# A change to a kernel

A Trainium2 kernel in raw Bass. Each change is traced through the code before it is run; then its result is given, and at the end why.

## The inputs

The reference program's inputs, by name, type and shape:

~~~text
x: float32 [12500, 256]
src: int32 [212500]
dst: int32 [212500]
L0_gnn_W: float32 [8, 256, 32]
L0_gnn_a_src: float32 [8, 32, 1]
L0_gnn_a_dst: float32 [8, 32, 1]
L0_ffn_Wr: float32 [256, 8]
L0_ffn_br: float32 [8]
L0_ffn_W1: float32 [8, 256, 256]
L0_ffn_b1: float32 [8, 256]
L0_ffn_g1: float32 [8, 256]
L0_ffn_be1: float32 [8, 256]
L0_ffn_m1: float32 [8, 256]
L0_ffn_v1: float32 [8, 256]
L0_ffn_W2: float32 [8, 256, 256]
L0_ffn_b2: float32 [8, 256]
L0_ffn_g2: float32 [8, 256]
L0_ffn_be2: float32 [8, 256]
L0_ffn_m2: float32 [8, 256]
L0_ffn_v2: float32 [8, 256]
L0_ffn_Wo: float32 [8, 256, 256]
L0_ffn_bo: float32 [8, 256]
L1_gnn_weight: float32 [512, 256]
L1_gnn_bias: float32 [256]
L1_ffn_gate_w: float32 [256, 8]
L1_ffn_gate_b: float32 [8]
L1_ffn_w1: float32 [8, 256, 1024]
L1_ffn_b1: float32 [8, 1024]
L1_ffn_w2: float32 [8, 1024, 256]
L1_ffn_b2: float32 [8, 256]
~~~

## The kernel

This version passes the check below. Parts that the changes do not touch are left out, as marked.

~~~python
import math
from contextlib import ExitStack
import concourse.bass as bass
from concourse import mybir
FP32 = mybir.dt.float32
BF16 = mybir.dt.bfloat16
F32R = mybir.dt.float32r
I32 = mybir.dt.int32
U32 = mybir.dt.uint32
ALU = mybir.AluOpType
ACT = mybir.ActivationFunctionType
AX = mybir.AxisListType
ADD, SUB, MUL, MAX, MIN = ALU.add, ALU.subtract, ALU.mult, ALU.max, ALU.min
REDUCE_MAX = bass.bass_isa.ReduceOp.max
P = 128
N = 12500
D = 256
KB = D // P
E = 212500
# ... lines 20 to 24 left out
NT = -(-N // P)
TAIL = N - (NT - 1) * P
NP = NT * P
GT = 7
NG = NT // GT
assert NG * GT == NT and NG % 2 == 0
ET = -(-E // P)
ETAIL = E - (ET - 1) * P
RB = -(-ET // P)
PADR = 37
# ... lines 35 to 50 stand in the diff
HUGE = 1e30
NA = D + H
TA = D + 2 * H
# ... lines 54 to 56 left out
TC = 256
CT = TC // P
SLOTS = -(-CAP // TC) * TC
# ... lines 60 to 67 left out
def build(nc, a, out, scratch):
    top = ExitStack()
    with top:
        def sem(ctx, name, pool_dma=False):
            if pool_dma:
                return top.enter_context(nc.semaphore(name))
            one = ctx.enter_context(nc.semaphore(name))
            of_phase.append(one)
            return one
        of_phase = []
        def phase(program, *args):
            with ExitStack() as ctx:
                program(nc, *args, ctx, sem, sbuf, psum)
                with nc.Block() as block:
                    @block.gpsimd
                    def _(gp):
                        for one in of_phase:
                            gp.sem_clear(one)
                of_phase.clear()
        def sbuf(ctx, name, shape, dt=FP32):
            return ctx.enter_context(nc.sbuf_tensor(name, shape, dt))
        def psum(ctx, name, shape=(P, 512), dt=FP32):
            return ctx.enter_context(nc.psum_tensor(name, list(shape), dt))
        k = {}
        k["void"] = scratch["void"]
        k["void_rows"] = iter(range(VOID))
# ... lines 94 to 100 stand in the diff
            k["Wr"] = sbuf(first, "mWr", [P, KB, NX])
            k["bo"] = sbuf(first, "mbo", [NX, D])
# ... lines 103 to 106 left out
            k["corr"] = sbuf(first, "corr", [P, NT, H])
            with ExitStack() as early:
# ... lines 109 to 115 stand in the diff
                phase(overflow, k, scratch)
            phase(attend_mix, a, k, scratch)
        phase(mean_route, a, k, scratch, out)
        phase(experts, a, k, scratch, out)
def first_turn(eng, k, one, count=1):
    for _ in range(count):
        n = next(k["void_rows"])
        eng.dma_start(k["void"][n:n + 1, :], k["ident"][0:1, 0:16]).then_inc(one, 16)
def prepare(nc, a, k, scratch, ctx, sem, sbuf, psum):
    raw = {n: sbuf(ctx, f"raw_{n}", [P, RB, P], I32) for n in ("src", "dst")}
# ... lines 126 to 136 left out
    tiles = sbuf(ctx, "tiles", [P, 2])
    tiles_i = sbuf(ctx, "tiles_i", [P, 2], I32)
    edge_i = sbuf(ctx, "edge_i", [P, 2, P], I32)
    edge = sbuf(ctx, "edge", [P, 2, P])
# ... lines 141 to 145 left out
    mini = sbuf(ctx, "visit_mini", [1, P])
    ends_d = nc.dram_tensor("tile_ends", (2, RB * P), FP32, kind="Internal").ap()
    ps = psum(ctx, "ps_p")
    def s_(name):
        return sem(ctx, "p_" + name)
    padded, loaded, consts, floats, turned = map(s_, ("padded", "loaded", "consts", "floats", "turned"))
    reduced, written, spread, dve, tiles_ok = map(s_, ("reduced", "written", "spread", "dve", "tiles_ok"))
    listed, span_ok = map(s_, ("listed", "span_ok"))
    fetched = [sem(ctx, f"p_fetched{i}", pool_dma=True) for i in range(2)]
    full = RB * P * P
    with nc.Block() as block:
        @block.gpsimd
        def _(gp):
            gp.memset(raw["src"][:, RB - 1, :], 0).then_inc(padded, 1)
            gp.memset(raw["dst"][:, RB - 1, :], NOWHERE).then_inc(padded, 1)
            gp.memset(pad["src"][:, :], 0).then_inc(padded, 1)
            gp.memset(pad["dst"][:, :], NOWHERE).then_inc(padded, 1)
            gp.iota(iota_i[:, :], [[1, RB * P]], base=0, channel_multiplier=0).then_inc(consts, 1)
            gp.iota(node0_i[:, :], [[P - 1, 2]], base=0, channel_multiplier=P).then_inc(consts, 1)
            gp.memset(k["ident"][:, :], 0.0).then_inc(consts, 1)
            gp.wait_ge(consts, 3)
            gp.affine_select(out=k["ident"][:, :], in_=k["ident"][:, :], compare_op=ALU.not_equal, fill=1.0,
                             base=0, pattern=[[-1, P]], channel_multiplier=1).then_inc(consts, 1)
# ... lines 169 to 171 left out
            for i in range(2):
                gp.indirect_dma_start(out=edge_i[:, i, :], out_offset=None,
                                      in_=scratch["dst_p"].rearrange("(r c) -> r c", c=P),
                                      in_offset=bass.IndirectOffsetOnAxis(ap=tiles_i[:, i:i + 1], axis=0)).then_inc(fetched[i], 16)
        @block.sync
        def _(sp):
# ... lines 178 to 188 left out
            for name in ("dst", "src"):
                to = scratch[name + "_p"]
                sp.dma_start(to[0:full].rearrange("(b r c) -> r b c", r=P, c=P), raw[name][:, :, :]).then_inc(listed, 16)
                sp.dma_start(to[full:EROWS * P].rearrange("(r c) -> r c", c=P), pad[name][:, :]).then_inc(listed, 16)
# ... lines 193 to 197 left out
            for i, to in enumerate((lows, highs)):
                sp.dma_start(to[:, :], ends_d[i:i + 1, :].to_broadcast([P, RB * P])).then_inc(spread, 16)
            sp.wait_ge(listed, 64)
        @block.vector
        def _(v):
            n = [0]
            def step(ins):
                n[0] += 1
                ins.then_inc(dve, 1)
                v.wait_ge(dve, n[0])
            v.wait_ge(loaded, 96)
            nc.vector.tensor_copy(dst_f[:, :, :], raw["dst"][:, :, :]).then_inc(floats, 1)
            v.wait_ge(floats, 1)
            nc.vector.tensor_reduce(ends[:, 0, :], dst_f[:, :, :], AX.X, MIN).then_inc(reduced, 1)
            nc.vector.tensor_reduce(ends[:, 1, :], dst_f[:, :, :], AX.X, MAX).then_inc(reduced, 1)
            v.wait_ge(consts, 5)
            step(nc.vector.tensor_copy(tile_no[:, :], iota_i[:, :]))
            step(nc.vector.tensor_copy(k["iota"][:, :], iota_i[:, 0:P]))
# ... lines 216 to 225 left out
            nc.vector.tensor_copy(tiles_i[:, :], tiles[:, :]).then_inc(tiles_ok, 1)
# ... lines 227 to 229 left out
            step(nc.vector.tensor_scalar(in1[:, :, :], edge[:, :, :], node0[:, 1:2], None, ALU.is_le))
            step(nc.vector.tensor_scalar(in2[:, :, :], edge[:, :, :], node0[:, 0:1], None, ALU.is_ge))
            step(nc.vector.tensor_tensor(in1[:, :, :], in1[:, :, :], in2[:, :, :], MUL))
            step(nc.vector.scalar_tensor_tensor(in2[:, 0, :], k["iota"][:, :], -float(P), in1[:, 0, :], ADD, MUL))
            step(nc.vector.scalar_tensor_tensor(in2[:, 1, :], k["iota"][:, :], 1.0, in1[:, 1, :], ADD, MUL))
            step(nc.vector.tensor_reduce(span[:, 0:1], in2[:, 0, :], AX.X, MIN))
            step(nc.vector.tensor_reduce(span[:, 1:2], in2[:, 1, :], AX.X, MAX))
            step(nc.vector.tensor_scalar(span[:, 0:1], span[:, 0:1], float(P), None, ADD))
            nc.vector.scalar_tensor_tensor(span[:, :], tiles[:, :], float(P), span[:, :], MUL, ADD).then_inc(span_ok, 1)
            v.wait_ge(turned, 1)
# ... lines 240 to 246 stand in the diff
        @block.tensor
        def _(pe):
# ... lines 249 to 252 left out
class Batch:
    def __init__(self, g, four, one, half):
        self.g, self.four, self.one, self.half, self.two = g, four, one, half, one % 2
# ... lines 256 to 259 left out
def project_attention(nc, a, k, scratch, ctx, sem, sbuf, psum):
# ... lines 261 to 274 left out
    def s_(name):
        return sem(ctx, "a_" + name)
    w_in, fold, const, stats, aggr, eps, rstd, normed, resid = map(s_, (
        "w_in", "fold", "const", "stats", "aggr", "eps", "rstd", "normed", "resid"))
    turned, xT_ok, prod, h_ok, max_ok, mall, s_out, passed = map(s_, (
        "turned", "xT", "prod", "h_ok", "max", "mall", "s_out", "passed"))
# ... lines 281 to 292 left out
    def rows(dram, g, n=GT):
        return dram[g * (GT * P):g * (GT * P) + n * P, :].rearrange("(t p) f -> p t f", p=P)
    with nc.Block() as block:
        @block.sync
        def _(sp):
            def load(g):
                many = P if g < NG - 1 else TAIL
                sp.dma_start(xg[g % 4][:, 0:GT - 1, :], rows(a["x"], g, GT - 1)).then_inc(x_in[g % 4], 16)
                at = (g * GT + GT - 1) * P
                sp.dma_start(xg[g % 4][0:many, GT - 1, :], a["x"][at:at + many, :]).then_inc(x_in[g % 4], 16)
# ... lines 303 to 329 left out
        def _(v):
# ... lines 331 to 372 left out
            def body(x):
                gp.wait_ge(aggr, x.g * GT + GT)
                hold(gp, passed)
                gp.tensor_scalar(ve[x.two][:, :], mv[x.two][:, :, 1], LN_EPS, None, ADD).then_inc(eps, 1)
                gp.wait_ge(eps, x.g + 1)
                gp.tensor_tensor(rs[x.two][:, :], ve[x.two][:, :], mhalf[:, :], ALU.pow).then_inc(rstd, 1)
# ... lines 379 to 433 left out
def hold(eng, passed):
    eng.sem_inc(passed, 1)
def node_numbers(nc, k, v, node_no, nodes_ok, passed):
    for par in range(2):
        nc.vector.tensor_scalar(node_no[par][:, :], k["iota"][:, :], float((par - 2) * P), None, ADD).then_inc(nodes_ok, 1)
# ... lines 439 to 459 left out
        last = nc.tensor.matmul(out, x[i], y[j], start=n == 0, stop=n == len(steps) - 1)
# ... lines 461 to 463 left out
        self.n, self.half, self.par = n, half, par
# ... lines 465 to 482 left out
    blank = sbuf(ctx, "b_blank", [P, NA])
# ... lines 484 to 491 left out
    one = [sbuf(ctx, f"b_one{i}", [1, 1]) for i in range(4)]
# ... lines 493 to 513 left out
    def s_(name):
        return sem(ctx, "b_" + name)
    w_in, bn_in, bn_T, bn_copied, bn_eps, bn_pow, bn_sub = map(s_, (
        "w_in", "bn_in", "bn_T", "bn_copied", "bn_eps", "bn_pow", "bn_sub"))
    const, exps_in, q_ok, pp_ok, pp_out, blank_ok, blanked = map(s_, (
        "const", "exps_in", "q_ok", "pp_ok", "pp_out", "blank_ok", "blanked"))
# ... lines 520 to 523 left out
    staged, ST_ok, z_ps, z_dv, z_done, dv, passed = map(s_, ("staged", "ST_ok", "z_ps", "z_dv", "z_done", "dv", "passed"))
    W_stage = [s_(f"W_stage{i}") for i in range(2)]
    W_high, W_low = map(s_, ("W_high", "W_low"))
    gathered = [sem(ctx, f"b_gathered{t}", pool_dma=True) for t in range(THIRDS)]
# ... lines 528 to 533 left out
        seen = eng.alloc_register(name)
        eng.reg_mov(seen, 0)
        def tile(n):
            count = eng.value_load(k["visits"][0:1, bass.ds(n + WIN0, 1)], min_val=1, max_val=ET)
            with eng.Fori(0, count) as w:
                window(eng.snap(seen, min_val=0, max_val=NT * ET), n, w)
                eng.reg_add(seen, seen, 1)
# ... lines 541 to 617 left out
            def step(ins):
                c[0] += 1
                ins.then_inc(dv, 1)
                v.wait_ge(dv, c[0])
# ... lines 622 to 633 left out
            step(nc.vector.tensor_scalar(tail[:, :], k["iota"][0:1, :], -float(NT), None, ADD))
# ... lines 635 to 701 left out
                nc.vector.tensor_scalar(hot[0:NT, :], k["iota"][0:NT, :], cc[0:NT, 1:2], cc[0:NT, 0:1], ALU.is_equal, MUL)\
# ... lines 703 to 706 left out
                    step(nc.vector.tensor_scalar(tail[:, :], k["iota"][0:1, :], tot[:, 0:1], float(NT), ALU.is_ge, MUL))
# ... lines 708 to 721 left out
            nc.vector.scalar_tensor_tensor(cand[:, 0:NT], k["iota"][0:1, 0:NT], na[:, :], cand[:, 0:NT], ALU.not_equal, MUL)\
# ... lines 723 to 776 left out
            def load(n):
                W, name, e = stages[n]
                for j in range(2):
                    s.dma_start(staged_w(n)[:, j, :, :], a["L0_ffn_" + name][e + j, :, :].rearrange("(k p) f -> p k f", p=P))\
                        .then_inc(W_stage[n % 2], 16)
# ... lines 782 to 796 left out
def overflow(nc, k, scratch, ctx, sem, sbuf, psum):
    node_i = sbuf(ctx, "o_node_i", [P, 2, NT + 1], I32)
    node = sbuf(ctx, "o_node", [P, 2, NT + 1])
    node_no = sbuf(ctx, "o_nodes", [P, P])
    src = sbuf(ctx, "o_src", [P, OT], I32)
    dst = sbuf(ctx, "o_dst", [P, OT], I32)
    dstb = sbuf(ctx, "o_dstb", [P, OT * P], I32)
    rows_ = sbuf(ctx, "o_rows", [P, OT, TA])
    S = sbuf(ctx, "o_S", [P, OT, P])
    ST = sbuf(ctx, "o_ST", [P, OT, P])
    f = sbuf(ctx, "o_f", [P, OT, 2 * H])
    V = sbuf(ctx, "o_V", [P, OT, NA])
    U = sbuf(ctx, "o_U", [P, NA])
    ps_e = psum(ctx, "o_ps_e")
    ps_acc = psum(ctx, "o_acc")
    def s_(name):
        return sem(ctx, "o_" + name)
    const, nodes_ok, staged, S_ok, E_ok, f_ok, w_ok, V_ok = map(s_, (
        "const", "nodes_ok", "staged", "S_ok", "E_ok", "f_ok", "w_ok", "V_ok"))
    summed, acc_ok, U_ok, kept, passed, node_ok = map(s_, ("summed", "acc_ok", "U_ok", "kept", "passed", "node_ok"))
    fetched = sem(ctx, "o_fetched", pool_dma=True)
    def pieces(eng, name, before, piece, after):
        seen = eng.alloc_register(name)
        eng.reg_mov(seen, 0)
        count = eng.value_load(k["listed"][0:1, P:P + 1], min_val=1, max_val=NT)
# ... lines 822 to 846 left out
            def after(it, n):
                sp.wait_ge(U_ok, it + 2)
                hold(sp, passed)
                sp.dma_start(scratch["over"][bass.ds(n * P, P), :], U[:, :]).then_inc(kept, 16)
                sp.wait_ge(kept, it * 16 + 16)
                hold(sp, passed)
# ... lines 853 to 857 left out
            def piece(r, n, w):
                gp.wait_ge(staged, r * 48 + 48)
                hold(gp, passed)
                for j in range(OT):
                    gp.indirect_dma_start(out=rows_[:, j, :], out_offset=None, in_=scratch["tab_a"],
                                          in_offset=bass.IndirectOffsetOnAxis(ap=src[:, j:j + 1], axis=0)).then_inc(fetched, 16)
# ... lines 864 to 869 left out
            def before(it, n):
                nc.vector.tensor_tensor(node_no[:, :], k["iota"][:, :],
                                        node[:, 0, bass.ds(n, 1)].to_broadcast([P, P]), ADD).then_inc(nodes_ok, 1)
                v.wait_ge(nodes_ok, it + 1)
                hold(v, passed)
# ... lines 875 to 897 left out
            def after(it, n):
                v.wait_ge(acc_ok, it + 1)
                hold(v, passed)
                nc.vector.tensor_copy(U[:, :], ps_acc[:, 0:NA]).then_inc(U_ok, 1)
# ... lines 902 to 906 left out
            def before(it, n):
                pe.wait_ge(U_ok, it + 1)
                hold(pe, passed)
                nc.tensor.matmul(ps_acc[:, 0:NA], k["zeros"][:, 0:P], k["zeros"][:, :], start=True, stop=False)
# ... lines 911 to 922 left out
            def after(it, n):
                nc.tensor.matmul(ps_acc[:, 0:NA], k["zeros"][:, 0:P], k["zeros"][:, :], start=False, stop=True).then_inc(acc_ok, 1)
# ... lines 925 to 930 left out
        self.par, self.side = tile % 2, i % 2
        self.size, self.first = QUARTERS[self.c], STARTS[self.c]
# ... lines 933 to 936 left out
def attend_mix(nc, a, k, scratch, ctx, sem, sbuf, psum):
# ... lines 938 to 942 left out
    pair = range(2)
# ... lines 944 to 946 left out
    S = sbuf(ctx, "m_S", [P, WT, P])
    src = sbuf(ctx, "m_src", [P, WT], I32)
    dst = sbuf(ctx, "m_dst", [P, WT], I32)
    dstb = [sbuf(ctx, f"m_dstb{i}", [P, QUARTERS[i] * P], I32) for i in pair]
    ST = [sbuf(ctx, f"m_ST{i}", [P, QUARTERS[i], P]) for i in pair]
    V = [sbuf(ctx, f"m_V{i}", [P, QUARTERS[i], NA]) for i in pair]
    f = sbuf(ctx, "m_f", [P, big, 2 * H])
    node_no = [sbuf(ctx, f"m_nodes{i}", [P, P]) for i in pair]
# ... lines 955 to 979 left out
    ps_acc = [psum(ctx, f"m_acc{i}") for i in pair]
    def s_(name):
        return sem(ctx, "m_" + name)
    const = s_("const")
    staged = [s_(f"staged{c}") for c in range(4)]
    gathered = [sem(ctx, f"m_gathered{c}", pool_dma=True) for c in range(4)]
    nodes_ok, S_ok, ST_ok, E_ok, f_ok, w_ok, V_ok, summed, U_ok = map(s_, (
        "nodes_ok", "S_ok", "ST_ok", "E_ok", "f_ok", "w_ok", "V_ok", "summed", "U_ok"))
    g_in = [s_(f"g_in{i}") for i in pair]
# ... lines 989 to 992 left out
    wT_ps, wT_ok, bo_ps, acc_ok = map(s_, ("wT_ps", "wT_ok", "bo_ps", "acc_ok"))
    p1_ok, h1_ok, p2_ok, h2_ok, y_ps, y_ok = map(s_, ("p1_ok", "h1_ok", "p2_ok", "h2_ok", "y_ps", "y_ok"))
    x2_out = [s_(f"x2_out{i}") for i in pair]
    passed, filled = map(s_, ("passed", "filled"))
# ... lines 997 to 1006 left out
    last = Group(Q - 1, (Q - 1) // 2, 0)
    def rows(dram, q):
        return dram[bass.ds(q.n * T2, T2), :].rearrange("(t p) f -> p t f", p=P)
    with nc.Block() as block:
# ... lines 1011 to 1026 left out
            def load(q):
                at_least(sp, g_free, q.n - 1)
                hold(sp, passed)
                at_least(sp, over_ok, q.n)
                hold(sp, passed)
                sp.dma_start(OV[:, :, :], rows(scratch["over"], q)).then_inc(g_in[q.par], 16)
                sp.dma_start(R[q.par][:, :, :], rows(scratch["resid_a"], q)).then_inc(g_in[q.par], 16)
# ... lines 1034 to 1082 left out
            def body(q, before, after):
                for e in range(NX):
                    gather(Slot(q, e + 3))
                    if e == 1 and before:
                        norm(q.n * 2 + 1, 1)
                    if e == 3 and after:
                        norm(q.n * 2 + 2, 0)
# ... lines 1090 to 1101 left out
                nc.vector.tensor_scalar(node_no[par][:, :], k["iota"][:, :], float((par - 2) * P), None, ADD).then_inc(nodes_ok, 1)
# ... lines 1103 to 1233 left out
            def add(q, e):
                p = q.par
                v.wait_ge(y_ps, q.n * NX + (e + 1))
                if e:
                    v.wait_ge(y_ok, q.n * (NX * GM) + e * GM)
                hold(v, passed)
                for j in range(GM):
                    nc.vector.scalar_tensor_tensor(acc[p][:, j, :], psY[:, j * D:(j + 1) * D], wg[p][:, j, e:e + 1],
                                                   acc[p][:, j, :], MUL, ADD).then_inc(y_ok, 1)
# ... lines 1243 to 1311 left out
        def _(pe):
# ... lines 1313 to 1342 left out
            def router(q):
                pe.wait_ge(XT_ok, q.n + 1)
                for j in range(GM):
                    for b in range(KB):
                        last_i = nc.tensor.matmul(psT[:, j * NX:(j + 1) * NX], XF[:, b, j * P:(j + 1) * P], Wr[:, b, :],
                                                  start=b == 0, stop=b == KB - 1)
                last_i.then_inc(lg_ps, 1)
# ... lines 1350 to 1390 left out
            def body(q, before, after):
# ... lines 1392 to 1418 left out
        def _(s):
# ... lines 1420 to 1463 left out
            def body(q, before, after):
# ... lines 1465 to 1467 left out
                for e in range(NX):
                    if e + 1 < NX:
                        relu1(q, e + 1)
                    if e == 7 and after:
# ... lines 1472 to 1475 left out
                    if e == 5 and after:
                        copy_turned(q.next(), XT[1 - q.par], XF, T_ok, XT_ok)
# ... lines 1478 to 1492 stand in the diff
    tri_f = sbuf(ctx, "tri_f", [P, P])
    tri = sbuf(ctx, "tri", [P, P], BF16)
    ones = sbuf(ctx, "ones", [P, P], BF16)
    e_i = sbuf(ctx, "e_i", [P, NX], I32)
    e_less = sbuf(ctx, "e_less", [P, NX])
    tok_i = sbuf(ctx, "tok_i", [P, 1], I32)
# ... lines 1499 to 1501 left out
    G = sbuf(ctx, "rG", [P, D])
# ... lines 1503 to 1508 left out
    rd, ss, t1, rn, ve, t2, rs = map(small, ("rd", "ss", "t1", "rn", "ve", "t2", "rs"))
    st, mv = small("st", 6), small("mv", 2)
    lg, ex, pr, eq, cm = (small(n, NX) for n in ("lg", "ex", "pr", "eq", "cm"))
    lm, nm, es, er, first, pos, over = map(small, ("lm", "nm", "es", "er", "first", "pos", "over"))
    oh = small("oh", NX, BF16)
    before_ = [small(f"before{i}", NX, BF16) for i in pair]
    slot_i = [small(f"slot_i{i}", 1, I32) for i in pair]
    xT = sbuf(ctx, "rxT", [P, D])
    cf = sbuf(ctx, "rcf", [1, NX])
    ps_acc = [psum(ctx, f"eb_acc{i}") for i in pair]
# ... lines 1519 to 1521 left out
    ps_l = psum(ctx, "r_ps_l")
    ps_c = psum(ctx, "r_ps_c")
# ... lines 1524 to 1535 stand in the diff
    w_in, const, tok_ok, ss_ok, x3_ok = map(s_, ("w_in", "const", "tok_ok", "ss_ok", "x3_ok"))
    o_ok, xl_ok, T_ok, xT_ok, lg_ps, le_in, le_ok, oh_ok, cum_ps, slot_ok = map(s_, (
# ... lines 1538 to 1561 stand in the diff
        return dram[bass.ds(n * P, P), :]
    with nc.Block() as block:
        @block.sync
        def _(sp):
            sp.dma_start(Wn[:, :, :], a["L1_gnn_weight"].rearrange("(k p) f -> p k f", p=P)).then_inc(w_in, 16)
            sp.dma_start(Wg[:, :, :], a["L1_ffn_gate_w"].rearrange("(k p) e -> p k e", p=P)).then_inc(w_in, 16)
            sp.dma_start(gb[:, :], a["L1_ffn_gate_b"].rearrange("(x e) -> x e", x=1).to_broadcast([P, NX])).then_inc(w_in, 16)
            sp.dma_start(bias[:, :], a["L1_gnn_bias"].rearrange("(x e) -> x e", x=1).to_broadcast([P, D])).then_inc(w_in, 16)
# ... lines 1570 to 1609 stand in the diff
            def scatter(n, half, par):
                gp.wait_ge(slot_ok, n + 1)
                hold(gp, passed)
# ... lines 1613 to 1661 stand in the diff
                    ins.then_inc(dv, 1)
                    v.wait_ge(dv, n * STEPS + c[0])
                def root(x, t, y):
                    step(nc.vector.tensor_scalar(y[:, :].bitcast(I32), x[:, :].bitcast(I32), -0.5, ROOT0, MUL, ADD))
                    for three in (3.0, 12.0, 768.0):
# ... lines 1667 to 1678 stand in the diff
                hold(v, passed)
                root(ss, t1, rn)
                v.wait_ge(x_out[par], half * 16 + 16)
                if not (isinstance(half, int) and half == 0):
                    v.wait_ge(sent[par], half * 16)
# ... lines 1684 to 1717 left out
                step(nc.vector.tensor_scalar(over[:, :], pos[:, :], float(CAP), float(FAR), ALU.is_ge, MUL))
                step(nc.vector.scalar_tensor_tensor(pos[:, :], pos[:, :], float(NX * SLOTS), over[:, :], ADD, ADD))
                nc.vector.scalar_tensor_tensor(slot_i[par][:, :], first[:, :], float(SLOTS), pos[:, :], MUL, ADD).then_inc(slot_ok, 1)
                assert c[0] == STEPS, c
# ... lines 1722 to 1740 stand in the diff
            nc.vector.tensor_scalar(cf[:, :], ps_l[0:1, 0:NX], float(CAP), 1.0 / TC, MIN, MUL).then_inc(tot_ok, 1)
            v.wait_ge(tot_ok, 1)
            nc.vector.tensor_scalar(cf[:, :], cf[:, :], 0.5 - 0.5 / TC, None, ADD).then_inc(tot_ok, 1)
            v.wait_ge(tot_ok, 2)
# ... lines 1745 to 1760 stand in the diff
                    of = XL[par][:, b * P:(b + 1) * P] if b < KB else G[:, (b - KB) * P:(b - KB + 1) * P]
                    last = nc.tensor.transpose(ps_g[:, b * P:(b + 1) * P], of, k["ident"][:, :])
                last.then_inc(TG_ok, 1)
            def project(n):
                pe.wait_ge(GT_ok, n + 1)
                pe.wait_ge(x3_ok, n + 2)
                hold(pe, passed)
                for b in range(2 * KB):
                    last = nc.tensor.matmul(ps_o[:, 0:D], GT_[:, b, :], Wn[:, b, :], start=b == 0, stop=b == 2 * KB - 1)
                last.then_inc(o_ok, 1)
# ... lines 1771 to 1776 left out
            def router(n):
                pe.wait_ge(xT_ok, n + 1)
                hold(pe, passed)
                for b in range(KB):
                    last = nc.tensor.matmul(ps_l[:, 0:NX], xT[:, b * P:(b + 1) * P], Wg[:, b, :], start=b == 0, stop=b == KB - 1)
                last.then_inc(lg_ps, 1)
            def position(n, par):
                pe.wait_ge(oh_ok, n + 1)
# ... lines 1785 to 1821 stand in the diff
            router(NT - 1)
            position(NT - 1, 1)
# ... lines 1824 to 1826 left out
        def _(s):
            s.sem_inc(acc_free, 2)
            for par in pair:
                first_turn(s, k, x_out[par])
            def body(n, half, par, last=False):
                s.wait_ge(TG_ok, n + 1)
                s.sem_inc(acc_free, 1)
# ... lines 1834 to 1838 left out
                if not last:
                    s.dma_start(rows(out, n), XR[par][:, D:2 * D]).then_inc(x_out[par], 16)
# ... lines 1841 to 1854 left out
def experts(nc, a, k, scratch, out, ctx, sem, sbuf, psum):
    pair = range(2)
    WF = KB * FH + FB * D
# ... lines 1858 to 1861 left out
    stage = [sbuf(ctx, f"xw_stage{i}", [P, WF]) for i in pair]
# ... lines 1863 to 1882 left out
    def s_(name):
        return sem(ctx, "x_" + name)
    b_in, b_T, b_ok, bc_ok, b2_in, blank = map(s_, ("b_in", "b_T", "b_ok", "bc_ok", "b2_in", "blank"))
# ... lines 1886 to 1889 left out
    dv, row_ok, row_free, passed = map(s_, ("dv", "row_ok", "row_free", "passed"))
    sent = sem(ctx, "x_sent", pool_dma=True)
    STEPS = 8
# ... lines 1893 to 1897 left out
    def piece(x, n):
        return x[:, n * WP:(n + 1) * WP]
    def all_experts(eng, name, before, chunk, after):
# ... lines 1901 to 1905 left out
        def step():
            eng.reg_add(done, done, 1)
            eng.reg_add(row, row, TC)
        def one(e, i, par, left):
            count = eng.value_load(k["chunks"][0:1, bass.ds(e, 1)], min_val=1, max_val=SLOTS // TC)
            eng.reg_mov(row, e * SLOTS)
            before(e, i, par, eng.snap(done, min_val=0, max_val=MOST))
            chunk(*here(), e, par, left > 0)
            step()
            with eng.Fori(1, count):
                chunk(*here(), e, par, False)
                step()
            after(e, i, par, left)
# ... lines 1919 to 1924 left out
    def nothing(*args):
# ... lines 1926 to 1932 left out
            def rows(row):
                return scratch["buf"][bass.ds(row, TC), :].rearrange("(t p) f -> p t f", p=P)
# ... lines 1935 to 1977 left out
                def step(ins):
                    n[0] += 1
                    ins.then_inc(dv, 1)
                    v.wait_ge(dv, g * STEPS + n[0])
# ... lines 1982 to 2037 left out
            def before(e, i, par, g):
                pe.wait_ge(W_low, e * PIECES + PIECES)
                hold(pe, passed)
# ... lines 2041 to 2072 left out
            def load(e, par):
                w1 = stage[par][:, 0:KB * FH].rearrange("p (k f) -> p k f", k=KB)
                w2 = stage[par][:, KB * FH:WF].rearrange("p (m f) -> p m f", m=FB)
                s.dma_start(w1, a["L1_ffn_w1"][bass.ds(e, 1), :, :].rearrange("x (k p) f -> p (x k) f", p=P)).then_inc(w_in[par], 16)
                s.dma_start(w2, a["L1_ffn_w2"][bass.ds(e, 1), :, :].rearrange("x (m p) f -> p (x m) f", p=P)).then_inc(w_in[par], 16)
# ... lines 2078 to 2123 left out
            def after(e, i, par, left):
                if left > 2:
                    s.wait_ge(W_low, e * PIECES + 2 * PIECES)
                    hold(s, passed)
                    load(e + 3, 1 - par)
# ... lines 2129 to 2139 left out
def kernel(**inputs):
# ... lines 2141 to 2145 left out
    for name in _INS:
        x = _np.ascontiguousarray(inputs[name])
        arrays[f"in_{name}_dram"] = x
        args[name] = nc.dram_tensor(f"in_{name}_dram", x.shape, mybir.dt.from_np(x.dtype), kind="ExternalInput").ap()
    scratch = {n: nc.dram_tensor(n, s, FP32, kind="Internal").ap() for n, s in _SCRATCH.items()}
    scratch.update({n: nc.dram_tensor(n, s, I32, kind="Internal").ap() for n, s in _INT_SCRATCH.items()})
# ... lines 2152 to 2155 left out
~~~

## The check

Each version is built for the chip and then run in the instruction-level simulator with its race detector on. The run must end, and the outputs must be finite and agree with the reference within bounds. A version can fail by a data race, a semaphore race, a deadlock, NaN or inf, wrong values, a read of memory that it has not written, or a refusal by the build. The simulator fills memory that was never written with NaN and refuses most reads of bytes that still belong to an earlier tile.

## Change 1, to the kernel above

~~~diff
--- before.py
+++ after.py
@@ -35,16 +35,13 @@
 EROWS = RB * P + PADR
 NOWHERE = 1 << 14
 VT = 128
-MW = 4
-MC = 4
-MS = MW * MC
-MM = 2
-MINI0 = VT
 WT = 18
 THIRDS = 6
 TT = WT // THIRDS
-WIN0 = 2 * VT
-OVER0 = 3 * VT
+WIN0 = VT
+OVER0 = 2 * VT
+LIST0 = 3 * VT
+MC = 4
 QUARTERS = (5, 4, 5, 4)
 STARTS = (0, 5, 9, 14)
 OT = 2
@@ -94,7 +91,8 @@
         k["ident"] = sbuf(top, "ident", [P, P])
         k["iota"] = sbuf(top, "iota", [P, P])
         k["zeros"] = sbuf(top, "zeros", [P, NA], BF16)
-        k["visits"] = sbuf(top, "visits", [1, 4 * VT], I32)
+        k["visits"] = sbuf(top, "visits", [1, 4 * VT + 1], I32)
+        k["listed"] = k["visits"][:, LIST0:LIST0 + P + 1]
         k["chunks"] = sbuf(top, "chunks", [1, NX], I32)
         with ExitStack() as first:
             k["W1"], k["W2"], k["Wo"] = (Split(sbuf, first, f"m{n}", [P, NX, KB, D]) for n in ("W1", "W2", "Wo"))
@@ -109,7 +107,6 @@
                 k["sd"] = sbuf(early, "sd", [P, NT, 2 * H])
                 k["amax"] = sbuf(early, "amax", [P, H])
                 k["over_row"] = sbuf(early, "over_row", [1, P])
-                k["listed"] = sbuf(early, "listed", [1, P + 1], I32)
                 phase(prepare, a, k, scratch)
                 phase(project_attention, a, k, scratch)
                 phase(bounds, a, k, scratch)
@@ -240,7 +237,7 @@
             step(nc.vector.tensor_copy(row[:, :], ps[0:1, 0:2 * P]))
             step(nc.vector.tensor_tensor(cnt[:, :], row[:, P:2 * P], row[:, 0:P], SUB))
             step(nc.vector.tensor_copy(k["visits"][:, 0:P], row[:, 0:P]))
-            for at, size, tiles_before in ((MINI0, MM * P, MS), (WIN0, WT * P, 0), (OVER0, OT * P, WT)):
+            for at, size, tiles_before in ((WIN0, WT * P, 0), (OVER0, OT * P, WT)):
                 step(nc.vector.tensor_scalar(mini[:, :], cnt[:, :], 1.0 / size, 0.5 - 0.5 / size - tiles_before * P / size, MUL, ADD))
                 step(nc.vector.tensor_scalar(k["visits"][:, at:at + P], mini[:, :], 1.0, None, MAX))
             step(nc.vector.tensor_scalar(k["over_row"][:, :], cnt[:, :], float(WT * P), None, ALU.is_gt))
@@ -1478,15 +1475,21 @@
             groups(s, body)
 def mean_route(nc, a, k, scratch, out, ctx, sem, sbuf, psum):
     pair = range(2)
-    T = MS + MM
     NR = D + 1
-    rows_ = [sbuf(ctx, f"eb_rows{i}", [P, T, NR]) for i in pair]
-    src_s = [sbuf(ctx, f"eb_src{i}", [P, MS], I32) for i in pair]
-    dst_s = [sbuf(ctx, f"eb_dst{i}", [P, MS], I32) for i in pair]
-    src_m = [sbuf(ctx, f"eb_src_m{i}", [P, MM], I32) for i in pair]
-    dst_m = [sbuf(ctx, f"eb_dst_m{i}", [P, MM], I32) for i in pair]
+    rows_ = [sbuf(ctx, f"eb_rows{i}", [P, WT, NR]) for i in pair]
+    src_s = [sbuf(ctx, f"eb_src{i}", [P, WT], I32) for i in pair]
+    dst_s = [sbuf(ctx, f"eb_dst{i}", [P, WT], I32) for i in pair]
+    o_src = sbuf(ctx, "eo_src", [P, OT], I32)
+    o_dst = sbuf(ctx, "eo_dst", [P, OT], I32)
+    o_rows = sbuf(ctx, "eo_rows", [P, OT, NR])
+    o_S = sbuf(ctx, "eo_S", [P, OT, P])
+    o_U = sbuf(ctx, "eo_U", [P, NR])
+    o_node_i = sbuf(ctx, "eo_node_i", [P, NT + 1], I32)
+    o_node = sbuf(ctx, "eo_node", [P, NT + 1])
+    o_nodes = sbuf(ctx, "eo_nodes", [P, P])
+    M = [sbuf(ctx, f"eb_sum{i}", [P, NR]) for i in pair]
     node_no = [sbuf(ctx, f"eb_nodes{i}", [P, P]) for i in pair]
-    S = [sbuf(ctx, f"eb_S{i}", [P, T, P]) for i in pair]
+    S = [sbuf(ctx, f"eb_S{i}", [P, WT, P]) for i in pair]
     Wg = sbuf(ctx, "rWg", [P, KB, NX])
     gb = sbuf(ctx, "rgb", [P, NX])
     bias = sbuf(ctx, "rbias", [P, D])
@@ -1524,12 +1527,11 @@
     def s_(name):
         return sem(ctx, "r_" + name)
     staged = [s_(f"staged{i}") for i in pair]
-    m_staged = [s_(f"m_staged{i}") for i in pair]
     gathered = [[sem(ctx, f"r_gathered{i}{c}", pool_dma=True) for c in range(MC)] for i in pair]
-    m_gathered = [sem(ctx, f"r_m_gathered{i}", pool_dma=True) for i in pair]
-    S_ok, used, nodes_ok, acc_ok, acc_free = map(s_, ("S_ok", "used", "nodes_ok", "acc_ok", "acc_free"))
-    mS_ok = [s_(f"mS_ok{i}") for i in pair]
-    m_used = [s_(f"m_used{i}") for i in pair]
+    o_fetched = sem(ctx, "r_o_fetched", pool_dma=True)
+    S_ok, summed, nodes_ok, acc_free = map(s_, ("S_ok", "summed", "nodes_ok", "acc_free"))
+    o_staged, o_node_ok, o_nodes_ok, o_S_ok, o_summed, o_acc_ok, o_U_ok, o_kept = map(s_, (
+        "o_staged", "o_node_ok", "o_nodes_ok", "o_S_ok", "o_summed", "o_acc_ok", "o_U_ok", "o_kept"))
     g_in = [s_(f"g_in{i}") for i in pair]
     x_out = [s_(f"x_out{i}") for i in pair]
     sent = [sem(ctx, f"r_sent{i}", pool_dma=True) for i in pair]
@@ -1538,24 +1540,29 @@
         "o_ok", "xl_ok", "T_ok", "xT_ok", "lg_ps", "le_in", "le_ok", "oh_ok", "cum_ps", "slot_ok"))
     G_ok, TG_ok, GT_ok = map(s_, ("G_ok", "TG_ok", "GT_ok"))
     dv, tot_ps, tot_ok, passed, blank = map(s_, ("dv", "tot_ps", "tot_ok", "passed", "blank"))
-    def tiles(eng, name, tile):
-        seen = [eng.alloc_register(f"{name}_{par}") for par in pair]
-        for par in pair:
-            eng.reg_mov(seen[par], 0)
-        def one(n, half, par):
-            def minis(body):
-                count = eng.value_load(k["visits"][0:1, bass.ds(n + MINI0, 1)], min_val=1, max_val=ET)
-                with eng.Fori(0, count) as it:
-                    body(eng.snap(seen[par], min_val=0, max_val=NT * ET), it)
-                    eng.reg_add(seen[par], seen[par], 1)
-            tile(n, half, par, minis)
-        for par in pair:
-            one(par, 0, par)
+    def tiles(eng, name, tile, excess):
+        tile(0, 0, 0)
+        excess(eng, name)
+        tile(1, 0, 1)
         with eng.Fori(1, NT // 2 - 1) as i:
             for par in pair:
-                one(i * 2 + par, i, par)
+                tile(i * 2 + par, i, par)
         for par in pair:
-            one(NT - 2 + par, NT // 2 - 1, par)
+            tile(NT - 2 + par, NT // 2 - 1, par)
+    def pieces(before, piece, after):
+        def excess(eng, name):
+            seen = eng.alloc_register(name + "_seen")
+            eng.reg_mov(seen, 0)
+            count = eng.value_load(k["listed"][0:1, P:P + 1], min_val=1, max_val=NT)
+            with eng.Fori(0, count) as it:
+                n = eng.value_load(k["listed"][0:1, bass.ds(it, 1)], min_val=0, max_val=NT)
+                many = eng.value_load(k["visits"][0:1, bass.ds(n + OVER0, 1)], min_val=1, max_val=ET)
+                before(it, n)
+                with eng.Fori(0, many) as w:
+                    piece(eng.snap(seen, min_val=0, max_val=NT * ET), n, w)
+                    eng.reg_add(seen, seen, 1)
+                after(it, n)
+        return excess
     def has(n, back):
         return not isinstance(n, int) or n >= back
     def rows(dram, n):
@@ -1570,40 +1577,56 @@
             edge = sp.alloc_register("r_sp_edge")
             def stage(n, par):
                 e0 = sp.value_load(k["visits"][0:1, bass.ds(n, 1)], min_val=0, max_val=ET * P)
-                sp.wait_ge(used, n * MC + MC)
+                sp.wait_ge(summed, n * MC + MC)
                 hold(sp, passed)
                 for to, name in ((src_s, "src_p"), (dst_s, "dst_p")):
-                    sp.dma_start(to[par][:, :], scratch[name][bass.ds(e0, MS * P)].rearrange("(p c) -> p c", c=MS))\
+                    sp.dma_start(to[par][:, :], scratch[name][bass.ds(e0, WT * P)].rearrange("(p c) -> p c", c=WT))\
                         .then_inc(staged[par], 16)
-            def tile(n, half, par, minis):
-                if not (isinstance(n, int) and n == NT - 1):
+            def tile(n, half, par):
+                if not (isinstance(n, int) and n in (0, NT - 1)):
                     stage(n + 1, 1 - par)
-                sp.reg_mov(edge, sp.value_load(k["visits"][0:1, bass.ds(n, 1)], min_val=0, max_val=ET * P))
-                sp.reg_add(edge, edge, MS * P)
+                if not (isinstance(n, int) and n == 0):
+                    load(n, par)
+            def load(n, par):
                 sp.wait_ge(x3_ok, n + 1)
                 hold(sp, passed)
                 sp.dma_start(XL[par][:, :], rows(scratch["tab_b"], n)).then_inc(g_in[par], 16)
                 sp.dma_start(X2[par][:, :], rows(scratch["x2"], n)).then_inc(g_in[par], 16)
-                def mini(g, it):
-                    sp.wait_ge(m_used[par], g + 1)
-                    hold(sp, passed)
-                    for to, name in ((src_m, "src_p"), (dst_m, "dst_p")):
-                        sp.dma_start(to[par][:, :], scratch[name][bass.ds(sp.snap(edge, min_val=0, max_val=EROWS * P - MM * P), MM * P)]
-                                     .rearrange("(p c) -> p c", c=MM)).then_inc(m_staged[par], 16)
-                    sp.reg_add(edge, edge, MM * P)
-                minis(mini)
+                sp.dma_start(M[par][:, :], rows(scratch["over"], n)[:, 0:NR]).then_inc(g_in[par], 16)
+            def piece(r, n, w):
+                sp.wait_ge(o_summed, r + 1)
+                hold(sp, passed)
+                sp.reg_mov(edge, w)
+                sp.reg_mul(edge, edge, OT * P)
+                sp.reg_add(edge, edge, sp.value_load(k["visits"][0:1, bass.ds(n, 1)], min_val=0, max_val=ET * P))
+                sp.reg_add(edge, edge, WT * P)
+                at = sp.snap(edge, min_val=0, max_val=EROWS * P - OT * P)
+                for to, name in ((o_src, "src_p"), (o_dst, "dst_p")):
+                    sp.dma_start(to[:, :], scratch[name][bass.ds(at, OT * P)].rearrange("(p c) -> p c", c=OT)).then_inc(o_staged, 16)
+            def after(it, n):
+                sp.wait_ge(o_U_ok, it + 2)
+                hold(sp, passed)
+                sp.dma_start(rows(scratch["over"], n)[:, 0:NR], o_U[:, :]).then_inc(o_kept, 16)
+                sp.wait_ge(o_kept, it * 16 + 16)
+                hold(sp, passed)
+            excess = pieces(nothing, piece, after)
+            def excess_then_load(eng, name):
+                excess(eng, name)
+                load(0, 0)
             stage(0, 0)
-            tiles(sp, "r_sp", tile)
+            stage(1, 1)
+            tiles(sp, "r_sp", tile, excess_then_load)
         @block.gpsimd
         def _(gp):
             gp.memset(ones[:, :], 1.0).then_inc(const, 1)
             gp.memset(tri_f[:, :], 1.0).then_inc(const, 1)
             gp.iota(e_i[:, :], [[1, NX]], base=-NX, channel_multiplier=0).then_inc(const, 1)
             gp.iota(tok_i[:, :], [[P, 1]], base=0, channel_multiplier=1).then_inc(const, 1)
-            gp.wait_ge(const, 4)
+            gp.iota(o_node_i[:, :], [[P, NT + 1]], base=0, channel_multiplier=0).then_inc(const, 1)
+            gp.wait_ge(const, 5)
             gp.affine_select(out=tri_f[:, :], in_=tri_f[:, :], compare_op=ALU.is_gt, fill=0.0,
                              base=0, pattern=[[1, P]], channel_multiplier=-1).then_inc(const, 1)
-            gp.wait_ge(blank, 4)
+            gp.wait_ge(blank, 5)
             def fetch(to, par, j, index, done):
                 gp.indirect_dma_start(out=rows_[par][:, to, 0:D], out_offset=None, in_=scratch["tab_b"],
                                       in_offset=bass.IndirectOffsetOnAxis(ap=index[:, j:j + 1], axis=0)).then_inc(done, 16)
@@ -1613,49 +1636,52 @@
                 gp.indirect_dma_start(out=scratch["buf"], out_offset=bass.IndirectOffsetOnAxis(ap=slot_i[par][:, 0:1], axis=0),
                                       in_=XR[par][:, :], in_offset=None,
                                       bounds_check=NX * SLOTS - 1, oob_is_err=False).then_inc(sent[par], 16)
-            def tile(n, half, par, minis):
+            def tile(n, half, par):
                 gp.wait_ge(staged[par], half * 32 + 32)
                 hold(gp, passed)
                 for c in range(MC):
-                    for j in range(c * MW, (c + 1) * MW):
+                    for j in range(STARTS[c], STARTS[c] + QUARTERS[c]):
                         fetch(j, par, j, src_s[par], gathered[par][c])
-                    if c == 2 and has(n, 2):
+                    if c == 1 and has(n, 2):
                         scatter(n - 2, half - 1, par)
-                def mini(g, it):
-                    gp.wait_ge(m_staged[par], g * 32 + 32)
-                    hold(gp, passed)
-                    for j in range(MM):
-                        fetch(MS + j, par, j, src_m[par], m_gathered[par])
-                minis(mini)
-            tiles(gp, "r_pool", tile)
+            def piece(r, n, w):
+                gp.wait_ge(o_staged, r * 32 + 32)
+                hold(gp, passed)
+                for j in range(OT):
+                    gp.indirect_dma_start(out=o_rows[:, j, 0:D], out_offset=None, in_=scratch["tab_b"],
+                                          in_offset=bass.IndirectOffsetOnAxis(ap=o_src[:, j:j + 1], axis=0)).then_inc(o_fetched, 16)
+            tiles(gp, "r_pool", tile, pieces(nothing, piece, nothing))
             for par in pair:
                 scatter(NT - 2 + par, NT // 2 - 1, par)
             for par in pair:
                 gp.wait_ge(sent[par], 16 * (NT // 2))
         @block.vector
         def _(v):
-            v.wait_ge(const, 5)
+            v.wait_ge(const, 6)
             nc.vector.tensor_copy(tri[:, :], tri_f[:, :]).then_inc(tok_ok, 1)
             nc.vector.tensor_copy(e_less[:, :], e_i[:, :]).then_inc(tok_ok, 1)
             for par in pair:
                 nc.vector.tensor_scalar(tok[par][:, :], tok_i[:, :], float((par - 2) * P), None, ADD).then_inc(tok_ok, 1)
                 nc.vector.memset(rows_[par][:, :, D:NR], 1.0).then_inc(blank, 1)
                 nc.vector.memset(before_[par][:, :], 0.0).then_inc(blank, 1)
+            nc.vector.memset(o_rows[:, :, D:NR], 1.0).then_inc(blank, 1)
+            nc.vector.tensor_copy(o_node[:, :], o_node_i[:, :]).then_inc(o_node_ok, 1)
             start = node_numbers(nc, k, v, node_no, nodes_ok, passed)
             v.wait_ge(w_in, 64)
             v.wait_ge(tok_ok, 4)
-            def incident(to, dst, par, n):
+            def incident(to, dst, numbers, n):
                 return nc.vector.tensor_tensor(
-                    to, node_no[par][:, :].rearrange("p (x n) -> p x n", x=1).to_broadcast([P, n, P]),
+                    to, numbers[:, :].rearrange("p (x n) -> p x n", x=1).to_broadcast([P, n, P]),
                     dst.rearrange("p (t y) -> p t y", y=1).to_broadcast([P, n, P]), ALU.is_equal)
             def build(n, half, par):
                 start(n, par)
                 v.wait_ge(staged[par], half * 32 + 32)
                 hold(v, passed)
                 for c in range(MC):
-                    incident(S[par][:, c * MW:(c + 1) * MW, :], dst_s[par][:, c * MW:(c + 1) * MW], par, MW).then_inc(S_ok, 1)
+                    at = slice(STARTS[c], STARTS[c] + QUARTERS[c])
+                    incident(S[par][:, at, :], dst_s[par][:, at], node_no[par], QUARTERS[c]).then_inc(S_ok, 1)
             def finish(n, half, par):
-                STEPS = 35
+                STEPS = 36
                 c = [0]
                 def step(ins):
                     c[0] += 1
@@ -1667,12 +1693,13 @@
                         step(nc.vector.scalar_tensor_tensor(t[:, :], y[:, :], x[:, :], y[:, :], MUL, MUL))
                         step(nc.vector.scalar_tensor_tensor(y[:, :], t[:, :], -three, y[:, :], ADD, MUL))
                     step(nc.vector.tensor_scalar(y[:, :], y[:, :], -1.0 / 8192, None, MUL))
-                v.wait_ge(acc_ok, n + 1)
-                v.wait_ge(g_in[par], half * 32 + 32)
-                hold(v, passed)
-                step(nc.vector.tensor_scalar(rd[:, :], ps_acc[par][:, D:NR], 1.0, None, MAX))
+                v.wait_ge(summed, n * MC + 3 * MC)
+                v.wait_ge(g_in[par], half * 48 + 48)
+                hold(v, passed)
+                step(nc.vector.tensor_tensor(M[par][:, :], ps_acc[par][:, 0:NR], M[par][:, :], ADD))
+                step(nc.vector.tensor_scalar(rd[:, :], M[par][:, D:NR], 1.0, None, MAX))
                 step(nc.vector.reciprocal(rd[:, :], rd[:, :]))
-                nc.vector.tensor_scalar(G[:, :], ps_acc[par][:, 0:D], rd[:, :], None, MUL).then_inc(G_ok, 1)
+                nc.vector.tensor_scalar(G[:, :], M[par][:, 0:D], rd[:, :], None, MUL).then_inc(G_ok, 1)
                 yield
                 step(nc.vector.tensor_tensor(X2[par][:, :], X2[par][:, :], bias[:, :], ADD))
                 v.wait_ge(ss_ok, n + 1)
@@ -1722,19 +1749,30 @@
                 yield
             v.sem_inc(x3_ok, 2)
             build(0, 0, 0)
-            def tile(n, half, par, minis):
+            def tile(n, half, par):
                 last = finish(n - 1, half if par else half - 1, 1 - par) if has(n, 1) else iter((0, 0, 0))
                 next(last)
                 if not (isinstance(n, int) and n == NT - 1):
                     build(n + 1, half + par, 1 - par)
                 next(last)
-                def mini(g, it):
-                    v.wait_ge(m_staged[par], g * 32 + 32)
-                    hold(v, passed)
-                    incident(S[par][:, MS:T, :], dst_m[par][:, :], par, MM).then_inc(mS_ok[par], 1)
-                minis(mini)
                 next(last)
-            tiles(v, "r_dve", tile)
+            def before(it, n):
+                nc.vector.tensor_tensor(o_nodes[:, :], k["iota"][:, :],
+                                        o_node[:, bass.ds(n, 1)].to_broadcast([P, P]), ADD).then_inc(o_nodes_ok, 1)
+                v.wait_ge(o_nodes_ok, it + 1)
+                hold(v, passed)
+            def piece(r, n, w):
+                v.wait_ge(o_staged, r * 32 + 32)
+                hold(v, passed)
+                incident(o_S[:, :, :], o_dst[:, :], o_nodes, OT).then_inc(o_S_ok, 1)
+                v.wait_ge(o_summed, r + 2)
+                hold(v, passed)
+            def after(it, n):
+                v.wait_ge(o_acc_ok, it + 1)
+                hold(v, passed)
+                nc.vector.tensor_copy(o_U[:, :], ps_acc[1][:, 0:NR]).then_inc(o_U_ok, 1)
+            v.wait_ge(o_node_ok, 1)
+            tiles(v, "r_dve", tile, pieces(before, piece, after))
             for _ in finish(NT - 1, NT // 2 - 1, 1):
                 pass
             v.wait_ge(tot_ps, 1)
@@ -1745,16 +1783,16 @@
             nc.vector.tensor_scalar(k["chunks"][:, :], cf[:, :], 1.0, None, MAX).then_inc(tot_ok, 1)
         @block.tensor
         def _(pe):
-            pe.sem_inc(used, 2 * MC)
-            for par in pair:
-                pe.sem_inc(m_used[par], 1)
+            pe.sem_inc(summed, 2 * MC)
+            pe.sem_inc(o_summed, 1)
+            pe.sem_inc(o_U_ok, 1)
             pe.wait_ge(w_in, 64)
             pe.wait_ge(tok_ok, 4)
-            pe.wait_ge(blank, 4)
-            def add(par, j, start=False):
-                return nc.tensor.matmul(ps_acc[par][:, 0:NR], S[par][:, j, :], rows_[par][:, j, :], start=start, stop=False)
+            pe.wait_ge(blank, 5)
+            def add(par, j):
+                return nc.tensor.matmul(ps_acc[par][:, 0:NR], S[par][:, j, :], rows_[par][:, j, :], start=j == 0, stop=j == WT - 1)
             def turn_mean(n, half, par):
-                pe.wait_ge(g_in[par], half * 32 + 32)
+                pe.wait_ge(g_in[par], half * 48 + 48)
                 pe.wait_ge(G_ok, n + 1)
                 hold(pe, passed)
                 for b in range(2 * KB):
@@ -1785,37 +1823,40 @@
                 hold(pe, passed)
                 nc.tensor.matmul(ps_c[:, 0:NX], tri[:, :], oh[:, :], start=True, stop=False)
                 nc.tensor.matmul(ps_c[:, 0:NX], ones[:, :], before_[par][:, :], start=False, stop=True).then_inc(cum_ps, 1)
-            def tile(n, half, par, minis):
+            def tile(n, half, par):
+                if has(n, 1):
+                    turn_mean(n - 1, half if par else half - 1, 1 - par)
+                    project(n - 1)
                 pe.wait_ge(acc_free, n + 1)
                 for c in range(MC):
-                    if c == 0 and has(n, 2):
-                        position(n - 2, par)
-                    pe.wait_ge(gathered[par][c], half * (16 * MW) + 16 * MW)
+                    pe.wait_ge(gathered[par][c], half * (16 * QUARTERS[c]) + 16 * QUARTERS[c])
                     pe.wait_ge(S_ok, n * MC + (c + 1))
                     hold(pe, passed)
-                    for j in range(c * MW, (c + 1) * MW):
-                        last = add(par, j, j == 0)
-                    last.then_inc(used, 1)
+                    for j in range(STARTS[c], STARTS[c] + QUARTERS[c]):
+                        last = add(par, j)
+                    last.then_inc(summed, 1)
                     if has(n, 1):
-                        if c == 0:
-                            turn_mean(n - 1, half if par else half - 1, 1 - par)
                         if c == 1:
-                            project(n - 1)
-                        if c == 3:
                             turn(n - 1, 1 - par)
-                def mini(g, it):
-                    pe.wait_ge(m_gathered[par], g * (16 * MM) + 16 * MM)
-                    pe.wait_ge(mS_ok[par], g + 1)
-                    hold(pe, passed)
-                    for j in range(MS, T):
-                        last = add(par, j)
-                    last.then_inc(m_used[par], 1)
-                minis(mini)
-                if has(n, 1):
-                    router(n - 1)
-                nc.tensor.matmul(ps_acc[par][:, 0:NR], k["zeros"][:, 0:P], k["zeros"][:, 0:NR], start=False, stop=True).then_inc(acc_ok, 1)
-            tiles(pe, "r_pe", tile)
-            position(NT - 2, 0)
+                            router(n - 1)
+                        if c == 2:
+                            position(n - 1, 1 - par)
+            def before(it, n):
+                pe.wait_ge(o_U_ok, it + 1)
+                hold(pe, passed)
+                nc.tensor.matmul(ps_acc[1][:, 0:NR], k["zeros"][:, 0:P], k["zeros"][:, 0:NR], start=True, stop=False)
+            def piece(r, n, w):
+                pe.wait_ge(o_S_ok, r + 1)
+                pe.wait_ge(o_fetched, r * (16 * OT) + 16 * OT)
+                hold(pe, passed)
+                for j in range(OT):
+                    last = nc.tensor.matmul(ps_acc[1][:, 0:NR], o_S[:, j, :], o_rows[:, j, :], start=False, stop=False)
+                last.then_inc(o_summed, 1)
+            def after(it, n):
+                nc.tensor.matmul(ps_acc[1][:, 0:NR], k["zeros"][:, 0:P], k["zeros"][:, 0:NR], start=False, stop=True).then_inc(o_acc_ok, 1)
+                pe.wait_ge(o_U_ok, it + 2)
+                hold(pe, passed)
+            tiles(pe, "r_pe", tile, pieces(before, piece, after))
             turn_mean(NT - 1, NT // 2 - 1, 1)
             project(NT - 1)
             turn(NT - 1, 1)
~~~

### Trace

1. Hunks in order.
   - Constants: MW, MS, MM and MINI0 go. WIN0 is 128, OVER0 256, LIST0 384, MC 4.
   - `visits` grows to 513 words, and `listed` becomes a view of it.
   - The early `listed` tensor goes.
   - The count loop in `prepare` now fills only WIN0 and OVER0.
   - `mean_route` buffers: WT-wide rows, S and indices; new `o_*` tensors and `M`.
   - Semaphores: `summed` replaces `used`/`acc_ok`, and `o_*` are new.
   - `tiles`/`pieces`: overflow runs once, between tile 0 and tile 1.
   - SP, Pool, Vector and Tensor bodies are rewritten to match.

2. Sizes. NT = 98, ET = 1661, RB = 13, EROWS = 1701. `visits` spans starts 0:128, WIN0 128:256, OVER0 256:384 and the list 384:513, which is exactly 4·128+1 words. No region overlaps another. `listed[0:1, P:P+1]` is word 512. The list is written in a part of the kernel left out, under the same key. New bytes per partition are 2056 (o_rows) + 1024 + 1028 + 396 + 396 + 512 + 2056 (M) + 16 = 7484. Growth is small, and rows, S and indices keep 18 columns, so no sum is needed.

3. Window buffers. `stage(n)` waits `summed >= n*MC + MC`. Tensor starts with 8 and adds 4 per tile, so 4n+4 means tile n-2 is summed. Stage 0 needs 4 and stage 1 needs 8, both met at once; stage 2 needs 12, after tile 0; stage 97 needs 392 = 8 + 4·96, after tile 95. `gathered[par][c]` rises by 16·QUARTERS[c] per use, matching `half * (16 * QUARTERS[c]) + 16 * QUARTERS[c]`. `S_ok` gets 4 per tile. The rewrites of src and dst sit directly behind that `summed` wait, and those of rows and S behind `staged`, hence behind that `summed` wait too. Closed by `sp.wait_ge(summed, n * MC + MC)`.

4. PSUM. `add` has start at j = 0 and stop at j = 17, with 257 fp32 = 1028 bytes in one bank. Tile n waits `acc_free >= n+1`, which is two initial plus bodies up to n-2. Vector reads the bank after `summed >= 4n+12`, that is, after all of tile n. The Trainium skill says matmuls start and complete in program order, so the last increment covers the group. The new `tensor_tensor` takes one PSUM input and one SBUF input, within the VectorE limit that the skill's PSUM page gives. STEPS rises from 35 to 36 for one added step.

5. Does the moved order on Tensor deadlock? In tile n, `turn_mean(n-1)` needs `G_ok >= n`. Vector gives that in part one of `finish(n-1)`, needing tile n-1 summed and `g_in` for n-1. SP's `load(n-1)` needs `x3_ok >= n`, which is finish(n-3) plus the two initial counts. At c = 1, `turn` and `router` need part two, which Vector reaches after `build(n+1)`; that needs stage n+1, hence only tile n-1 summed. At c = 2, `position(n-1)` releases part three. Pool's `scatter(n-2)` at c = 1 needs finish(n-2), served by Tensor in tile n-1. No wait points forward. The final `position(NT-2, 0)` is now done inside tile 97, and `position(NT-1, 1)` remains after `router(NT - 1)`.

6. Overflow loop. Piece 0: SP needs `o_summed >= 1` (the seed); Pool and Vector need `o_staged >= 32`; Tensor needs `o_S_ok >= 1` and `o_fetched >= 32`; it then sets `o_summed` to 2, which Vector awaits as r+2. Piece 1 repeats with 2, 64, 2, 64, 3. `o_U_ok` starts at 1, so it+2 means this tile's copy. `ps_acc[1]` is free before tile 1, and Tensor waits for the copy before going on.

7. Is `o_U` overwritten while its DMA still reads it? SP waits `o_kept >= it*16+16` before the next piece is staged, and Vector's next `after` comes behind that `o_staged`. Each listed tile has at least one piece (`min_val=1`), so the order holds.

8. Reads of `over`. Loads from tile 0 on are issued on SP after `excess`, so after the last `o_kept` wait; `excess_then_load` puts `load(0, 0)` last. Unlisted tiles need zeros there. `b_blank` of width NA and the semaphore `blanked` suggest this, and attend_mix reads every row, but the writing lines are left out. `M[par]` is refilled only after `x3_ok >= n+1`, behind the G read. `g_in` takes three DMAs, and both printed waits use 48.

9. Counts at the start. `const` reaches 5 before the affine_select and 6 after it; Vector waits 6. `blank` receives 4 + 1 = 5, and Pool and Tensor wait 5. `o_node` has 99 columns for n up to 98. The last slice start is bounded by `EROWS * P - OT * P` = 217472, above 212500 + 2304.

10. New names. `pieces`, `load`, `excess_then_load`, `incident` and `slice` are all defined before use. `pieces(nothing, piece, after)` on SP and `pieces(nothing, piece, nothing)` on Pool use `nothing`. Where is it bound? The only printed definition is `    def nothing(*args):`, indented inside `experts`, a separate function, and so not visible in `mean_route`. The old `mean_route` had no use for such a hook, and the diff adds no definition: the lines from `def s_(name):` through `def rows(dram, n):` stand printed without one, and the local `pieces` takes its arguments from the caller. A module-level `nothing` could only sit in left-out lines, and `experts` defining its own speaks against one. On the printed lines, evaluating `excess = pieces(nothing, piece, after)` raises an unresolved name while the kernel is being built.

11. Weighing. The semaphore counts, buffer reuse and PSUM groups close. The riskiest new access is the read of `over` into `M`, closed for listed tiles by `sp.wait_ge(o_kept, it * 16 + 16)`. What remains is the unbound `nothing`, which would stop the build before anything runs, on every schedule. It is uncertain only as far as an unseen module-level definition may exist. The forecast is a build failure, with a pass as the alternative.

Verdict before the run: the build refuses it (chance of passing: 42 in 100).

### Result

The version passed the check.

## Why change 1 passed

A near version failed with a semaphore race:

~~~text
SemaphoreRace: PE (I-15479) waits for semaphore $120 r_g_in0 >= 32, which can be met by SP (I-13803) (incremented it to 16), SP (I-13804) (incremented it to 32) and also by SP (I-13804) (incremented it to 32), SP (I-13805) (incremented it to 48): on hardware the wait may pass after either.
~~~

From that version to this one:

~~~diff
--- before.py
+++ after.py
@@ -1793,5 +1793,5 @@
                 return nc.tensor.matmul(ps_acc[par][:, 0:NR], S[par][:, j, :], rows_[par][:, j, :], start=j == 0, stop=j == WT - 1)
             def turn_mean(n, half, par):
-                pe.wait_ge(g_in[par], half * 32 + 32)
+                pe.wait_ge(g_in[par], half * 48 + 48)
                 pe.wait_ge(G_ok, n + 1)
                 hold(pe, passed)
~~~

The riskiest point is `g_in`. The change adds a third DMA per tile: `load` issues `XL`, `X2` and the new `M`, each with `.then_inc(g_in[par], 16)`. The count per use rises from 32 to 48, so every wait on it must change.

Here both do: Vector has `v.wait_ge(g_in[par], half * 48 + 48)`, and Tensor, in `turn_mean`, has `pe.wait_ge(g_in[par], half * 48 + 48)`.

The near version kept `half * 32 + 32` on Tensor alone. With half = 0 that is 32, while three SP increments lead to 48. The message says the wait on `r_g_in0 >= 32` can be met by I-13803 and I-13804, or by I-13804 and I-13805. The DMA page agrees: the writes of DMAs are not ordered with each other, and with several in flight on one semaphore an intermediate value does not say which data has landed. Only the full 48 means that all three are in.

In the near version Tensor also waits for `G_ok`, which Vector raises after its own wait for 48. The `XL` data was thus likely ordered anyway, and the fault is in the wait itself; a chip was not run.

The deciding rule is that a wait must not be open to an increment it did not count, unless that increment is ordered after the wait or after the increments that the wait counted; the message shows the third DMA's increment, which is ordered after neither.

The trace in hindsight. Step 10 went wrong. It took `excess = pieces(nothing, piece, after)` to raise an unresolved name, because the only printed `    def nothing(*args):` seems to lie inside `experts`. The build resolved the name, so it is bound somewhere not printed. The step itself granted that a definition could stand in left-out lines, yet step 11 made the absence of a printed one the forecast. A second definition inside `experts` does not exclude another in an outer scope. What the printed code supported was an open question, not a fault.

Step 8 reached the real risk and counted rightly: three DMAs, both waits 48. It did not say why a lower wait would fail, namely that any two of three unordered DMAs could meet it. These counts hold when redone: 7484 bytes, 392 for stage 97, 4n+12 for Vector, 217472 for the slice bound. The passing version does not have the build fault that the trace named.

To carry over. When a change adds a DMA to a semaphore that several engines wait on, recompute the threshold in every wait on it, because a total short of the full sum can be met by different DMAs when their completions are not ordered. A name whose definition may lie in left-out lines is an open question and not a build fault.
